# A change to a kernel

A Trainium2 kernel in raw Bass. Each change is traced through the code before it is run; then its result is given, and at the end why.

## The inputs

From the reference program:

~~~python
kernel_name = 'mk_pixart_seq_d2_seqx_r4_0e4c78'
~~~

The reference program's inputs, by name, type and shape:

~~~text
x: float32 [4, 512, 256]
cond_1024: float32 [4, 256]
ctx_1024: float32 [4, 64, 256]
mask_BxS2_bf0: bool [4, 64]
L0_xcond_ada_w: float32 [256, 1536]
L0_xcond_ada_b: float32 [1536]
L0_xcond_qkv_w: float32 [256, 768]
L0_xcond_qkv_b: float32 [768]
L0_xcond_sa_proj_w: float32 [256, 256]
L0_xcond_sa_proj_b: float32 [256]
L0_xcond_q_w: float32 [256, 256]
L0_xcond_q_b: float32 [256]
L0_xcond_kv_w: float32 [256, 512]
L0_xcond_kv_b: float32 [512]
L0_xcond_ca_proj_w: float32 [256, 256]
L0_xcond_ca_proj_b: float32 [256]
L0_xcond_fc1_w: float32 [256, 1024]
L0_xcond_fc1_b: float32 [1024]
L0_xcond_fc2_w: float32 [1024, 256]
L0_xcond_fc2_b: float32 [256]
L1_xcond_W_mod: float32 [256, 1536]
L1_xcond_b_mod: float32 [1536]
L1_xcond_W_qkv: float32 [256, 768]
L1_xcond_b_qkv: float32 [768]
L1_xcond_W_proj: float32 [256, 256]
L1_xcond_b_proj: float32 [256]
L1_xcond_W_qc: float32 [256, 256]
L1_xcond_b_qc: float32 [256]
L1_xcond_W_kvc: float32 [256, 512]
L1_xcond_b_kvc: float32 [512]
L1_xcond_W_cproj: float32 [256, 256]
L1_xcond_b_cproj: float32 [256]
L1_xcond_W_mlp1: float32 [256, 1024]
L1_xcond_b_mlp1: float32 [1024]
L1_xcond_W_mlp2: float32 [1024, 256]
L1_xcond_b_mlp2: float32 [256]
~~~

## The kernel

This version passes the check below. Parts that the changes do not touch are left out, as marked.

~~~python
from contextlib import ExitStack
import concourse.bass as bass
from concourse import mybir
ALU = mybir.AluOpType
ACT = mybir.ActivationFunctionType
AX = mybir.AxisListType
F32 = mybir.dt.float32
BF16 = mybir.dt.bfloat16
U8 = mybir.dt.uint8
P = 128
B, N, D = 4, 512, 256
H, HD = 16, 16
S = 64
DF = 4 * D
TN = N // P
KC = D // P
MC = DF // P
G = 4
NG = H // G
HC = H // KC
EPS = 1e-6
SCALE = float(HD) ** -0.5
Q_TERMS = (0, 0, 1, 1, 0, 2)
K_TERMS = (0, 1, 0, 1, 2, 0)
ROWS = HD * len(Q_TERMS)
QK_ORDER = (0, 2, 1, 3)
AT_PROJ, AT_NORM2, AT_CROSS, AT_CROSS2, AT_CMROW, AT_ATTEND = 4, 8, 24, 26, 28, 32
AT_NORM3, AT_MLP2 = 44, 52
TILES = H * TN
AT_HALF2 = AT_MLP2 + (TILES - AT_MLP2) // TN * 2
QK_AT = (4, 6, 8, 10)
MROW_LAG = 4
LAYER = [
    dict(mod_w="L0_xcond_ada_w", mod_b="L0_xcond_ada_b", qkv_w="L0_xcond_qkv_w", qkv_b="L0_xcond_qkv_b",
# ... lines 35 to 42 left out
GELU = [ACT.Gelu, ACT.Gelu_apprx_tanh]
SHIFT_A, SCALE_A, GATE_A, SHIFT_M, SCALE_M, GATE_M = range(6)
def build(nc, a, out):
    ctx = ExitStack()
    with ctx:
        def sb(name, shape, dt=F32):
            t = ctx.enter_context(nc.sbuf_tensor(name, shape, dt))
            return t[tuple(slice(None) for _ in shape)]
        def sem(name):
            return ctx.enter_context(nc.semaphore(name))
        w_qk = sb("w_qk", [P, KC, 2 * D])
        w_v = sb("w_v", [P, KC, D])
        w_p = sb("w_p", [P, KC, D])
        w_q = sb("w_q", [P, KC, D])
        w_c = sb("w_c", [P, KC, D])
        w_1 = sb("w_1", [P, KC, DF])
        w_2 = sb("w_2", [P, MC, D])
        rows = sb("rows", [P, 5, D])
        b_v, b_p, b_c, b_2, b_cv = (rows[:, i, :] for i in range(5))
# ... lines 62 to 65 left out
        col1 = columns[:, 12:12 + MC]
        cols = columns[:, 12 + MC:]
        colq = sb("colq", [P, 4])
        modc = sb("modc", [P, 12, B])
        gate = sb("gate", [P, B, 2, D])
# ... lines 71 to 75 left out
        xn_b = sb("xn_b", [P, TN, D])
        xt_b = sb("xt_b", [P, KC, N])
# ... lines 78 to 84 left out
        hid = big[:, :, :, :].rearrange("p a b n -> p (a b) n")
# ... lines 86 to 99 left out
        mv = sb("mv", [P, TN, 2])
        rstd = sb("rstd", [P, TN])
        half = sb("half", [P, TN])
        rsum = sb("rsum", [P, TN, G])
        ident = sb("ident", [P, P])
# ... lines 105 to 120 left out
        A = ctx.enter_context(nc.psum_tensor("A", [P, 4, 512], F32))
        R = ctx.enter_context(nc.psum_tensor("R", [P, 2, 512], F32))
        OA = ctx.enter_context(nc.psum_tensor("OA", [P, 512], F32))
        MI = ctx.enter_context(nc.psum_tensor("MI", [P, 512], F32))
# ... lines 125 to 139 left out
        lnv_b = sem("lnv_b")
        lnr_b = sem("lnr_b")
        ln_b = sem("ln_b")
# ... lines 143 to 152 left out
        s_max = sem("s_max")
# ... lines 154 to 166 left out
        ot_full = sem("ot_full")
        ot_ready = sem("ot_ready")
        pj_full = sem("pj_full")
        x1 = sem("x1")
        xg1 = sem("xg1")
        xtb_full = sem("xtb_full")
        xtb_ready = sem("xtb_ready")
        cq_full = sem("cq_full")
# ... lines 175 to 189 left out
        cot_full = sem("cot_full")
        cot_ready = sem("cot_ready")
        cpj_full = sem("cpj_full")
        x2 = sem("x2")
        xg2 = sem("xg2")
        xtc_full = sem("xtc_full")
        xtc_ready = sem("xtc_ready")
        h_full = sem("h_full")
        h_ready = sem("h_ready")
        mo_full = sem("mo_full")
        x3 = sem("x3")
        xg3 = sem("xg3")
# ... lines 202 to 205 left out
        LPE, LACT, LDVE, LPOOL = 8, 3, 9, 7
# ... lines 207 to 214 left out
                def ld(dst, src):
                    e.dma_start(dst, src).then_inc(ld_w, 16)
# ... lines 217 to 237 left out
            def stack_cross_keys(L):
                e.wait_ge(lp_pool, LPOOL * L + 7)
                for c in range(KC):
                    for t, k in enumerate(K_TERMS):
                        e.dma_start(ckst[HD * t:HD * (t + 1), HC * c:HC * (c + 1), :],
                                    cpart[:, k, c, 0:B * S]).then_inc(lp_dma, 16)
            def stack_self(s):
                for i, j in enumerate(QK_ORDER):
                    c, dst, terms = j % 2, (qst, kst)[j // 2], (Q_TERMS, K_TERMS)[j // 2]
                    if s:
                        e.wait_ge(st_full, 32 * (s - 1) + 16 * (c + 1))
                    e.wait_ge(parts, 4 * s + i + 1)
                    for t, k in enumerate(terms):
                        e.dma_start(dst[HD * t:HD * (t + 1), HC * c:HC * (c + 1), :],
                                    part[:, k, j, :]).then_inc(stack[c], 16)
            def max_rows(s, g):
                e.wait_ge(mrow_ready, NG * s + g + 1)
                e.dma_start(qst[ROWS:ROWS + 3, G * g:G * (g + 1), :], mrow[:, g % 2, :]).then_inc(mrd[g], 16)
            def stack_cross(s):
                e.wait_ge(cst_full, NG * s)
                for c in range(KC):
                    e.wait_ge(cparts, KC * s + c + 1)
                    for t, k in enumerate(Q_TERMS):
                        e.dma_start(cqst[HD * t:HD * (t + 1), HC * c:HC * (c + 1), :],
                                    cpart[:, k, c, :]).then_inc(cstack, 16)
            def cross_max_rows(s):
                e.wait_ge(cmrow_ready, s + 1)
                e.dma_start(cqst[ROWS + 1:ROWS + 4, :, :], cmrow[:, :]).then_inc(cmrd, 16)
            def store(s):
                e.wait_ge(x3, 2 * (s + 1))
                e.dma_start(out[s - B].rearrange("(t p) d -> p t d", p=P), x[:, s - B, :, :]).then_inc(st_out, 16)
# ... lines 269 to 292 left out
        NLD = 22 * 16
        @block.gpsimd
        def _(e):
            n = [0]
            def link(ins):
                n[0] += 1
                ins.then_inc(c_pool, 1)
                e.wait_ge(c_pool, n[0])
            def constants():
                e.memset(ident[:, :], 0.0).then_inc(c_pool, 1)
                link(e.memset(identb[:, :], 0.0))
                n[0] += 1
# ... lines 305 to 311 left out
                link(e.memset(cv[0:S, :, :, HD:2 * HD], 1.0))
                link(e.memset(cv[S:P, :, :, 3 * HD:4 * HD], 1.0))
                link(e.memset(kst[ROWS:ROWS + 3, :, :], 1.0))
                link(e.memset(cqst[ROWS:ROWS + 4, :, :], 1.0))
                e.memset(ckst[ROWS:ROWS + 4, :, :], 1.0).then_inc(consts, 1)
                e.wait_ge(consts, 1)
            def power(v, r, vs, rs, target):
                e.wait_ge(vs, target)
                link(e.tensor_scalar(r, v, EPS, 1.0, ALU.add, ALU.mult))
                e.tensor_tensor(r, r, half[:, 0:r.shape[1]], ALU.pow).then_inc(rs, 1)
            def split(f, p0, p1, p2, done):
                link(e.tensor_scalar(p0, f, 1.0, 0.0, ALU.mult, ALU.add))
                link(e.tensor_tensor(f, f, p0, ALU.subtract))
                link(e.tensor_scalar(p1, f, 1.0, 0.0, ALU.mult, ALU.add))
                e.tensor_tensor(p2, f, p1, ALU.subtract).then_inc(done, 1)
            def prepare(L):
                if L:
                    e.wait_ge(cst_full, NG * B * L)
                    pass
                base = LPOOL * L
                if L:
                    e.wait_ge(lp_dve, LDVE * L + 4)
                    link(e.tensor_scalar(rstd[:, 0:2], mv[:, 0:2, 1], EPS, 1.0, ALU.add, ALU.mult))
                    e.tensor_tensor(rstd[:, 0:2], rstd[:, 0:2], half[:, 0:2], ALU.pow).then_inc(lp_pool, 5)
                else:
                    e.memset(rstd[:, 0:2], 1.0).then_inc(lp_pool, 5)
                for c in range(KC):
                    e.wait_ge(lp_act, LACT * L + 2 + c)
                    if L == 0 and c == 0:
                        pass
                    split(ckf[:, c, :], cpart[:, 0, c, 0:B * S], cpart[:, 1, c, 0:B * S], cpart[:, 2, c, 0:B * S], lp_pool)
            def self_parts(s):
                for i, j in enumerate(QK_ORDER):
                    e.wait_ge(qk_evac, 4 * s + i + 1)
                    if i == 0 and s:
                        e.wait_ge(stack0, 192 * s)
                        e.wait_ge(stack1, 192 * s)
                    split(qf[:, i % 2, :], part[:, 0, j, :], part[:, 1, j, :], part[:, 2, j, :], parts)
            def max_parts(s, g):
                e.wait_ge(s_max, 64 * s + 16 * (g + 1))
                if g == 0:
                    e.wait_ge(mrow_full, NG * s)
                f = nmax[:, g, :, :]
                link(e.tensor_scalar(mp[:, g, :, 0, :], f, 1.0, 0.0, ALU.mult, ALU.add))
                link(e.tensor_tensor(nres[:, :, :], f, mp[:, g, :, 0, :], ALU.subtract))
                link(e.tensor_scalar(mp[:, g, :, 1, :], nres[:, :, :], 1.0, 0.0, ALU.mult, ALU.add))
                link(e.tensor_tensor(mp[:, g, :, 2, :], nres[:, :, :], mp[:, g, :, 1, :], ALU.subtract))
                e.tensor_scalar(nres[:, :, :], f, 1.0, 0.0, ALU.mult, ALU.add).then_inc(nmparts, 1)
            def add_bias(s, b_row, gate_row, ready, target, done):
                e.wait_ge(ready, target)
                b = s % B
                if gate_row is not None:
                    link(e.tensor_tensor(gbt[:, :], gate_row, b_row, ALU.mult))
                    b_row = gbt[:, :]
                e.tensor_tensor(x[:, b, :, :], x[:, b, :, :], b_row.unsqueeze(1).broadcast_to([P, TN, D]),
                                ALU.add).then_inc(done, 1)
            constants()
            for L in range(2):
                prepare(L)
                def pre(s):
                    power(mv[:, :, 1], rstd[:, :], lnv_a, lnr_a, s + 1)
                    add_bias(s, b_p, gate[:, s % B, 0, :], ln_a, s + 1, xg1)
                    self_parts(s)
                pre(B * L)
                for g in range(NG):
                    max_parts(B * L, g)
                for s in range(B * L, B * L + B):
                    more = s % B < B - 1
                    if more:
                        pre(s + 1)
                    power(mv[:, :, 1], rstd[:, :], lnv_b, lnr_b, 2 * s + 1)
                    add_bias(s, b_c, None, ln_b, 2 * s + 1, xg2)
                    if more:
                        max_parts(s + 1, 0)
                        max_parts(s + 1, 1)
                    power(mv[:, :, 1], rstd[:, :], lnv_b, lnr_b, 2 * s + 2)
                    add_bias(s, b_2, gate[:, s % B, 1, :], ln_b, 2 * s + 2, xg3)
                    if more:
                        max_parts(s + 1, 2)
                        max_parts(s + 1, 3)
        @block.vector
        def _(e):
            n = [0]
            def link(ins):
                n[0] += 1
                ins.then_inc(c_dve, 1)
                e.wait_ge(c_dve, n[0])
            def statistics(src, vs):
                for t in range(TN):
                    ins = e.bn_stats(stat[:, t, :], src[:, t, :])
                link(ins)
                for t in range(TN):
                    ins = e.bn_aggr(mv[:, t, :], stat[:, t, :])
                ins.then_inc(vs, 1)
            def normalise(src, dst, vs, rs, done, k):
                e.wait_ge(vs, k)
                e.wait_ge(rs, k)
                for t in range(TN):
                    ins = e.tensor_scalar(dst[:, t, :], src[:, t, :], mv[:, t, 0:1], rstd[:, t:t + 1],
                                          ALU.subtract, ALU.mult)
                ins.then_inc(done, 1)
            def prepare(L):
                base = LDVE * L
                n_ = LAYER[L]
# ... lines 416 to 422 left out
                else:
                    e.wait_ge(h_ready, MC * B * L)
                    link(e.memset(ckst[ROWS:ROWS + 1, :, :], 0.0))
                def permute(dst, src):
                    return e.tensor_copy(dst.rearrange("p (j d h) -> p j d h", d=HD, h=HC),
                                         src.rearrange("p (j h d) -> p j d h", d=HD, h=HC))
# ... lines 429 to 435 left out
                if L == 0:
                    link(e.tensor_copy(csT[:, :, :], MI[:, 0:KC * B].rearrange("p (k b) -> p k b", k=KC)))
                    link(e.tensor_copy(csb[:, :, :, :], csT[:, :, :].unsqueeze(3).broadcast_to([P, KC, B, P])))
                e.tensor_copy(columns[:, :], MI[:, 256:256 + 20 + MC]).then_inc(lp_dve, 1)
                e.wait_ge(lp_dve, base + 1)
                link(e.tensor_scalar(colq[:, 0:2], cols[:, 0:2], SCALE, None, ALU.mult))
                e.tensor_scalar(colq[:, 2:4], cols[:, 4:6], SCALE, None, ALU.mult).then_inc(lp_dve, 1)
                e.wait_ge(lp_pe, LPE * L + 2)
                e.tensor_tensor(modc[:, :, :], MI[:, 0:12 * B].rearrange("p (j b) -> p j b", j=12),
# ... lines 445 to 481 left out
            def modulate(full, k, ready, dst, scale, shift, b, src):
                for c in range(KC):
                    e.wait_ge(full, k + c + 1)
                    e.tensor_scalar(dst[:, c, :], src[:, c, :], modc[:, 2 * scale + c, b:b + 1],
                                    modc[:, 2 * shift + c, b:b + 1], ALU.mult, ALU.add).then_inc(ready, 1)
            def pre(s):
                b = s % B
                if s == 0:
                    e.wait_ge(ld_x, 16)
                elif s >= B:
                    e.wait_ge(x3, 2 * (s - B + 1))
                e.wait_ge(xta_full, KC * s)
                statistics(x[:, b, :, :], lnv_a)
                normalise(x[:, b, :, :], xn_a, lnv_a, lnr_a, ln_a, s + 1)
                e.wait_ge(v_full, 2 * s)
                modulate(xta_full, KC * s, xta_ready, xt_a, SCALE_A, SHIFT_A, b, R)
            def values(s):
                e.wait_ge(av_done, 16 * s)
                for i in range(2):
                    e.wait_ge(v_full, 2 * s + i + 1)
                    e.tensor_tensor(vaug[:, 2 * i:2 * i + 2, :, 0:HD],
                                    R[:, i, :].rearrange("p (t h d) -> p t h d", t=2, h=H),
                                    b_v.rearrange("p (h d) -> p h d", h=H).unsqueeze(1).broadcast_to([P, 2, H, HD]),
                                    ALU.add).then_inc(v_ready, 1)
            def maxes(s, m0, m1):
                if s is None:
                    return
                if m0 == 0:
                    e.wait_ge(nmparts, NG * s)
                for m in range(m0, m1):
                    h, t = m // TN, m % TN
                    e.wait_ge(s_full, TILES * s + m + 1)
                    e.tensor_reduce(nmax[:, h // G, t, h % G:h % G + 1], R[:, m % 2, :], AX.X, ALU.max,
                                    negate=True).then_inc(s_max, 1)
            def unnormalised(s, g):
                e.wait_ge(av_done, 16 * s + 4 * (g + 1))
                if g >= 2:
                    e.wait_ge(ut_full, NG * s + g - 1)
                elif s:
                    e.wait_ge(cut_full, NG * s)
                e.tensor_copy(u[:, g % 2, :], OA[:, :]).then_inc(u_ready, 1)
            def out_norm(k, g, ut, on):
                e.wait_ge(ut, k + 1)
                m = MI[:, :].rearrange("p (t j d) -> p t j d", t=TN, j=G)
                link(e.reciprocal(rsum[:, :, :], m[:, :, :, HD]))
                dst = xn_b[:, :, HD * G * g:HD * G * (g + 1)].rearrange("p t (j d) -> p t j d", j=G)
                e.tensor_tensor(dst, m[:, :, :, 0:HD], rsum[:, :, :].unsqueeze(3).broadcast_to([P, TN, G, HD]),
                                ALU.mult).then_inc(on, 1)
            def residual(s, full, xg, xs, gate_row, banks, halves=(0, 1)):
                b = s % B
                e.wait_ge(xg, s + 1)
                for i in halves:
                    e.wait_ge(full, 2 * s + i + 1)
                    y = banks[:, i, :].rearrange("p (t n) -> p t n", t=2)
                    if gate_row is not None:
                        e.wait_ge(xs, 2 * s + i)
                        link(e.tensor_tensor(tmp[:, :, :], y, gate_row.unsqueeze(1).broadcast_to([P, 2, D]), ALU.mult))
                        y = tmp[:, :, :]
                    e.tensor_tensor(x[:, b, 2 * i:2 * i + 2, :], y, x[:, b, 2 * i:2 * i + 2, :], ALU.add).then_inc(xs, 1)
            def split(f, p0, p1, p2, done):
                link(e.tensor_copy(p0, f))
                link(e.tensor_tensor(f, f, p0, ALU.subtract))
                link(e.tensor_copy(p1, f))
                e.tensor_tensor(p2, f, p1, ALU.subtract).then_inc(done, 1)
            def cross_parts(s):
                e.wait_ge(cstack, 192 * s)
                e.wait_ge(lp_dma, 192 * (s // B + 1))
                for c in range(KC):
                    e.wait_ge(cq_evac, KC * s + c + 1)
                    split(qf[:, c, :], cpart[:, 0, c, :], cpart[:, 1, c, :], cpart[:, 2, c, :], cparts)
            def cross_max(s, t0):
                e.wait_ge(cmrow_full, s)
                for t in (t0, t0 + 1):
                    e.wait_ge(cs_full, TN * s + t + 1)
                    i = 2 * (t % 2)
                    e.tensor_reduce(cnmax[:, t, :], A[:, i:i + 2, :].rearrange("p i (h n) -> p (i h) n", n=S),
                                    AX.X, ALU.max, negate=True).then_inc(cs_max, 1)
            def cross_max_parts(s):
                e.wait_ge(cs_max, TN * (s + 1))
                f = cnmax[:, :, :]
                link(e.tensor_copy(cmp_[:, :, 0, :], f))
                link(e.tensor_tensor(cnres[:, :, :], f, cmp_[:, :, 0, :], ALU.subtract))
                link(e.tensor_copy(cmp_[:, :, 1, :], cnres[:, :, :]))
                e.tensor_tensor(cmp_[:, :, 2, :], cnres[:, :, :], cmp_[:, :, 1, :], ALU.subtract).then_inc(cnmparts, 1)
            for L in range(2):
# ... lines 567 to 570 left out
                for s in range(B * L, B * L + B):
                    b = s % B
                    nxt = s + 1 if b < B - 1 else None
                    if nxt is not None:
                        pre(nxt)
                    e.wait_ge(xtc_full, KC * s)
                    for g in range(NG):
                        unnormalised(s, g)
                        out_norm(NG * s + g, g, ut_full, on_ready)
                    maxes(nxt, 0, AT_PROJ)
                    residual(s, pj_full, xg1, x1, gate[:, b, 0, :], A[:, 2:4, :])
                    e.wait_ge(x1, 2 * (s + 1))
                    e.wait_ge(ot_full, KC * (s + 1))
                    statistics(x[:, b, :, :], lnv_b)
                    maxes(nxt, AT_PROJ, AT_NORM2)
                    normalise(x[:, b, :, :], xn_b, lnv_b, lnr_b, ln_b, 2 * s + 1)
                    cross_parts(s)
                    if nxt is not None:
                        values(nxt)
                    maxes(nxt, AT_NORM2, AT_CROSS)
                    cross_max(s, 0)
                    maxes(nxt, AT_CROSS, AT_CROSS2)
                    cross_max(s, 2)
                    cross_max_parts(s)
                    maxes(nxt, AT_CROSS2, AT_ATTEND)
                    e.wait_ge(xtb_full, KC * (s + 1))
                    for g in range(NG):
                        maxes(nxt, AT_ATTEND + 2 * g, AT_ATTEND + 2 * g + 2)
                        out_norm(NG * s + g, g, cut_full, con_ready)
                    residual(s, cpj_full, xg2, x2, None, A[:, 2:4, :])
                    e.wait_ge(x2, 2 * (s + 1))
                    e.wait_ge(cot_full, KC * (s + 1))
                    statistics(x[:, b, :, :], lnv_b)
                    maxes(nxt, AT_ATTEND + 2 * NG, AT_NORM3)
                    normalise(x[:, b, :, :], xn_b, lnv_b, lnr_b, ln_b, 2 * s + 2)
                    e.wait_ge(cpj_full, 2 * (s + 1))
                    modulate(xtc_full, KC * s, xtc_ready, xt_b, SCALE_M, SHIFT_M, b, A)
                    maxes(nxt, AT_NORM3, AT_HALF2)
                    residual(s, mo_full, xg3, x3, gate[:, b, 1, :], A[:, 0:2, :], (0,))
                    maxes(nxt, AT_HALF2, TILES)
                    residual(s, mo_full, xg3, x3, gate[:, b, 1, :], A[:, 0:2, :], (1,))
        @block.scalar
        def _(e):
            def prepare(L):
                if L == 0:
                    e.wait_ge(ld_c, 32)
                    e.activation(cs[:, :], cond[:, :], ACT.Silu).then_inc(lp_act, 1)
                else:
                    e.activation(colq[0:1, 3:4], colq[0:1, 3:4], ACT.Copy) if False else None
                for c in range(KC):
                    e.wait_ge(lp_pe, LPE * L + 7 + c)
                    if c == 0 and L == 0:
                        e.wait_ge(ld_w, NLD)
                    e.activation(ckf[:, c, :], R[:, c, 0:B * S], ACT.Identity, bias=cols[:, 6 + c:7 + c]).then_inc(lp_act, 1 if L == 0 or c == 0 else 2)
            def qk(s, i):
                j = QK_ORDER[i]
                if i == 0:
                    e.wait_ge(lp_dve, LDVE * (s // B) + 2)
                    e.wait_ge(cparts, KC * (s if s % B == 0 else s - 1))
                e.wait_ge(qk_full, 4 * s + i + 1)
                if i >= 2:
                    e.wait_ge(parts, 4 * s + i - 1)
                if j < 2:
                    ins = e.activation(qf[:, i % 2, :], R[:, i % 2, :], ACT.Identity, bias=colq[:, j:j + 1], scale=SCALE)
                else:
                    ins = e.activation(qf[:, i % 2, :], R[:, i % 2, :], ACT.Identity, bias=cols[:, j:j + 1])
                ins.then_inc(qk_evac, 1)
            def row(s, g):
                if s is None:
                    return
                k = NG * s + g
                e.wait_ge(mrow_full, k + 1)
                if k >= 2:
                    e.wait_ge(mrd[(k - 2) % NG], 16 * ((k - 2) // NG + 1))
                e.copy(mrow[:, g % 2, :], R[0:3 * G, 0, :]).then_inc(mrow_ready, 1)
            def exps(s, n):
                if n == 0:
                    e.wait_ge(mo_full, 2 * s)
                    if s % B == 0:
                        e.wait_ge(lp_pe, LPE * (s // B + 1))
                for m in (2 * n, 2 * n + 1):
                    e.wait_ge(st_full, 32 * s + m + 1)
                    if m >= 4:
                        e.wait_ge(av_done, 16 * s + (m - 4) // 2 + 1)
                    e.activation(big[:, m % 4, :, :], A[:, 2 - 2 * (m % 2):4 - 2 * (m % 2), :], ACT.Exp).then_inc(exp_done, 1)
            def copies(full, k, dst, ready, src, free, fk):
                e.wait_ge(free, fk)
                for c in range(KC):
                    e.wait_ge(full, k + c + 1)
                    e.copy(dst[:, c, :], src[:, c, :]).then_inc(ready, 1)
            def cross_q(s, nxt):
                e.wait_ge(parts, 4 * (s + 1 if nxt is None else nxt + 1))
                for c in range(KC):
                    e.wait_ge(cq_full, KC * s + c + 1)
                    e.activation(qf[:, c, :], A[:, 2 + c, :], ACT.Identity, bias=colq[:, 2 + c:3 + c],
                                 scale=SCALE).then_inc(cq_evac, 1)
            def cross(s, nxt):
                e.wait_ge(cmrow_full, s + 1)
                e.wait_ge(cmrd, 16 * s)
                e.copy(cmrow[:, :], MI[0:3 * H, :]).then_inc(cmrow_ready, 1)
                e.wait_ge(av_done, 16 * (s + 1))
                e.wait_ge(ut_full, NG * (s + 1))
                for g in range(NG + 1):
                    if g < NG:
                        e.wait_ge(cst_full, NG * s + g + 1)
                        i = 2 * (g % 2)
                        e.activation(big[:, g, :, :], A[:, i:i + 2, :], ACT.Exp).then_inc(cexp_done, 1)
                    if g:
                        e.wait_ge(cav_done, NG * s + g)
                        if g > 2:
                            e.wait_ge(cut_full, NG * s + g - 2)
                        e.copy(u[:, (g - 1) % 2, :], OA[:, :]).then_inc(cu_ready, 1)
                    if 2 * (g - 1) == 32 + MROW_LAG - AT_ATTEND:
                        row(nxt, 1)
            def gelu(s):
                e.wait_ge(cav_done, NG * (s + 1))
                for m in range(MC):
                    e.wait_ge(h_full, MC * s + m + 1)
                    e.activation(hid[:, m, :], A[:, m % 4, :], GELU[s // B], bias=col1[:, m:m + 1]).then_inc(h_ready, 1)
            for L in range(2):
                prepare(L)
                for i in range(4):
                    qk(B * L, i)
                for g in range(NG - 1):
                    row(B * L, g)
                for s in range(B * L, B * L + B):
                    nxt = s + 1 if s % B < B - 1 else None
                    for n in range(16):
                        exps(s, n)
                        if n == 1:
                            row(s, NG - 1)
                        if nxt is not None and n in QK_AT:
                            qk(nxt, QK_AT.index(n))
                    copies(ot_full, KC * s, xt_b, ot_ready, A, h_full, MC * s)
                    copies(xtb_full, KC * s, xt_b, xtb_ready, A, pj_full, 2 * (s + 1))
                    cross_q(s, nxt)
                    row(nxt, 0)
                    cross(s, nxt)
                    copies(cot_full, KC * s, xt_b, cot_ready, A, cq_full, KC * (s + 1))
                    gelu(s)
                    row(nxt, 2)
        @block.tensor
        def _(e):
            def mm(o, l, r, start=True, stop=True):
                return e.matmul(o, l, r, start=start, stop=stop, skip_group_check=True)
            def prepare(L):
                if L == 0:
                    e.wait_ge(lp_act, 1)
                    e.wait_ge(consts, 1)
                    for k in range(KC):
                        ins = e.transpose(MI[:, k * B:(k + 1) * B], cs[:, k * P:(k + 1) * P], ident[0:B, 0:B])
                else:
                    e.wait_ge(con_ready, NG * B * L)
                    e.wait_ge(c_dve, 0)
                e.wait_ge(ld_w, NLD * (L + 1))
                e.transpose(MI[:, 256:256 + 12 + MC], colr[:, :], ident[0:12 + MC, 0:12 + MC])
                e.wait_ge(lp_cols, L + 1)
                e.transpose(MI[:, 268 + MC:276 + MC], colpp[:, :], ident[0:8, 0:8]).then_inc(lp_pe, 1)
                e.wait_ge(lp_dve, LDVE * L + 1)
                for j in range(12):
                    for k in range(KC):
                        ins = mm(MI[:, j * B:(j + 1) * B], w_mod[:, k, j * P:(j + 1) * P], csT[:, k, :],
                                 k == 0, k == KC - 1)
                ins.then_inc(lp_pe, 1)
                for b in range(B):
                    for i, m in enumerate((GATE_A, GATE_M)):
                        for k in range(KC):
                            ins = mm(A[:, b, i * D:(i + 1) * D], csb[:, k, b, :], w_mod[:, k, m * D:(m + 1) * D],
                                     k == 0, k == KC - 1)
                ins.then_inc(lp_pe, 1)
                e.wait_ge(lp_dve, LDVE * L + 5)
                for k in range(KC):
                    for i in range(2):
                        ins = e.transpose(R[:, k, i * P:(i + 1) * P], cxn[:, i, k * P:(k + 1) * P], ident[:, :])
                ins.then_inc(lp_pe, 1)
                e.wait_ge(lp_dve, LDVE * L + 6)
                for b in range(B):
                    for o in (0, S):
                        for k in range(KC):
                            ins = mm(A[o:o + S, b, 0:D], cxT[:, k, b * S:(b + 1) * S], w_kv[:, k, D:2 * D],
                                     k == 0, k == KC - 1)
                    if b % 2:
                        ins.then_inc(lp_pe, 1)
                for c in range(KC):
                    for k in range(KC):
                        ins = mm(R[:, c, 0:B * S], w_ck[:, k, c * P:(c + 1) * P], cxT[:, k, :],
                                 k == 0, k == KC - 1)
                    ins.then_inc(lp_pe, 1)
            def transposes(src, dst, full):
                for c in range(KC):
                    for t in range(TN):
                        ins = e.transpose(dst[:, c, t * P:(t + 1) * P], src[:, t, c * P:(c + 1) * P], ident[:, :])
                    ins.then_inc(full, 1)
            def rows_out(src, w, dst, full, kc):
                for i in range(2):
                    for t in (2 * i, 2 * i + 1):
                        for k in range(kc):
                            ins = mm(dst[:, i, (t % 2) * D:(t % 2 + 1) * D], src[:, k, t * P:(t + 1) * P], w[:, k, :],
                                     k == 0, k == kc - 1)
                    ins.then_inc(full, 1)
            def norm_rows(s):
                e.wait_ge(ln_a, s + 1)
                e.wait_ge(s_max, TILES * s)
                e.wait_ge(mrow_ready, NG * s)
                if s % B == 0:
                    e.wait_ge(lp_act, LACT * (s // B + 1))
                transposes(xn_a, R, xta_full)
            def qk(s, i):
                e.wait_ge(xta_ready, KC * (s + 1))
                if i >= 2:
                    e.wait_ge(qk_evac, 4 * s + i - 1)
                for k in range(KC):
                    ins = mm(R[:, i % 2, :], w_qk[:, k, QK_ORDER[i] * P:(QK_ORDER[i] + 1) * P], xt_a[:, k, :],
                             k == 0, k == KC - 1)
                ins.then_inc(qk_full, 1)
            def values(s):
                e.wait_ge(qk_evac, 4 * (s + 1))
                if s % B:
                    e.wait_ge(s_max, TILES * s + AT_NORM2)
                rows_out(xt_a, w_v, R, v_full, KC)
            def scores_rows(s, m0, m1):
                if s is None:
                    return
                if m0 == 0:
                    e.wait_ge(qk_evac, 4 * (s + 1))
                if m0 == (AT_NORM2 if s % B else 0):
                    e.wait_ge(v_ready, 2 * (s + 1))
                for m in range(m0, m1):
                    h, t = m // TN, m % TN
                    if m % (TILES // KC) == 0:
                        e.wait_ge(stack[h // HC], 192 * (s + 1))
                    if m >= 2:
                        e.wait_ge(s_max, TILES * s + m - 1)
                    if m % 16 == MROW_LAG and m > 16:
                        max_row(s, m // 16 - 1)
                        e.wait_ge(mrow_ready, NG * s + m // 16)
                    mm(R[:, m % 2, :], qst[0:ROWS, h, t * P:(t + 1) * P], kst[0:ROWS, h, :]).then_inc(s_full, 1)
            def max_row(s, g):
                if g == NG - 1:
                    e.wait_ge(s_max, TILES * (s + 1))
                e.wait_ge(nmparts, NG * s + g + 1)
                for t in range(TN):
                    ins = mm(R[0:3 * G, 0, t * P:(t + 1) * P], mp[:, g, t, :, :].rearrange("p a b -> p (a b)"), identb[:, :])
                ins.then_inc(mrow_full, 1)
            def un_transpose(k, g, ur, ut, free):
                e.wait_ge(ur, k + 1)
                for f, v in free:
                    e.wait_ge(f, v)
                for t in range(TN):
                    ins = e.transpose(MI[:, t * P:(t + 1) * P], u[:, g % 2, t * P:(t + 1) * P], ident[:, :])
                ins.then_inc(ut, 1)
            def attend(s, nxt):
                def st(g, kc):
                    for i in range(2):
                        m = 32 * s + 2 * (4 * g + kc) + i
                        if m % 32 >= 2:
                            e.wait_ge(exp_done, m - 1)
                        elif m % 32 == 1:
                            e.wait_ge(x3, 2 * s)
                        for j in (2 * i, 2 * i + 1):
                            h = G * g + j
                            ins = mm(A[:, (j + 2) % 4, :], kst[0:ROWS + 3, h, kc * P:(kc + 1) * P], qst[0:ROWS + 3, h, :])
                        ins.then_inc(st_full, 1)
                def av(g, kc):
                    e.wait_ge(exp_done, 32 * s + 2 * (4 * g + kc) + 2)
                    if kc == 0:
                        if g:
                            e.wait_ge(u_ready, NG * s + g)
                        else:
                            e.wait_ge(cu_ready, NG * s)
                    for j in range(G):
                        ins = mm(OA[32 * j:32 * j + 32, :], vaug[:, kc, G * g + j, :], big[:, 2 * (kc % 2) + j // 2, j % 2, :],
                                 kc == 0, kc == TN - 1)
                    ins.then_inc(av_done, 1)
# ... lines 845 to 862 left out
                        last = (g, kc)
                av(*last)
                un_transpose(NG * s + NG - 1, NG - 1, u_ready, ut_full, [(on_ready, NG * s + NG - 1)])
            def post_self(s, nxt):
                e.wait_ge(on_ready, NG * (s + 1))
                e.wait_ge(exp_done, 32 * (s + 1))
                transposes(xn_b, A, ot_full)
                scores_rows(nxt, 0, AT_PROJ)
                e.wait_ge(ot_ready, KC * (s + 1))
                rows_out(xt_b, w_p, A[:, 2:4, :], pj_full, KC)
            def cross(s, nxt):
                b = s % B
                scores_rows(nxt, AT_PROJ, AT_NORM2)
                e.wait_ge(ln_b, 2 * s + 1)
                transposes(xn_b, A, xtb_full)
                e.wait_ge(xtb_ready, KC * (s + 1))
                e.wait_ge(x1, 2 * (s + 1))
                for c in range(KC):
                    for k in range(KC):
                        ins = mm(A[:, 2 + c, :], w_q[:, k, c * P:(c + 1) * P], xt_b[:, k, :], k == 0, k == KC - 1)
                    ins.then_inc(cq_full, 1)
                if nxt is not None:
                    values(nxt)
                scores_rows(nxt, AT_NORM2, AT_CROSS)
                e.wait_ge(cstack, 192 * (s + 1))
                e.wait_ge(cq_evac, KC * (s + 1))
                e.wait_ge(lp_dma, 192 * (s // B + 1))
                for t in range(TN):
                    if t == 2:
                        scores_rows(nxt, AT_CROSS, AT_CROSS2)
# ... lines 893 to 907 left out
                def st(g):
                    if g >= 2:
                        e.wait_ge(cexp_done, NG * s + g - 1)
                    for j in range(G):
                        o = S * (j % 2)
                        ins = mm(A[o:o + S, 2 * (g % 2) + j // 2, :], ckst[:, G * g + j, b * S:(b + 1) * S], cqst[:, G * g + j, :])
                    ins.then_inc(cst_full, 1)
                def av(g):
                    e.wait_ge(cexp_done, NG * s + g + 1)
                    if g:
                        e.wait_ge(cu_ready, NG * s + g)
                    else:
                        e.wait_ge(u_ready, NG * (s + 1))
                    for i in range(2):
                        ins = mm(OA[S * i:S * (i + 1), :], cv[:, b, 2 * g + i, :], big[:, g, i, :])
                    ins.then_inc(cav_done, 1)
# ... lines 924 to 927 left out
                    av(g)
                    scores_rows(nxt, AT_ATTEND + 2 * g, AT_ATTEND + 2 * g + 2)
                    un_transpose(NG * s + g, g, cu_ready, cut_full,
                                 [(con_ready, NG * s + g)] if g else [(cmrow_ready, s + 1)])
                e.wait_ge(con_ready, NG * (s + 1))
                e.wait_ge(cexp_done, NG * (s + 1))
                transposes(xn_b, A, cot_full)
                e.wait_ge(cot_ready, KC * (s + 1))
                rows_out(xt_b, w_c, A[:, 2:4, :], cpj_full, KC)
                scores_rows(nxt, AT_ATTEND + 2 * NG, AT_NORM3)
            def mlp(s, nxt):
                e.wait_ge(ln_b, 2 * s + 2)
                transposes(xn_b, A, xtc_full)
                e.wait_ge(xtc_ready, KC * (s + 1))
                e.wait_ge(x2, 2 * (s + 1))
                for m in range(MC):
                    if m >= 4:
                        e.wait_ge(h_ready, MC * s + m - 3)
                    for k in range(KC):
                        ins = mm(A[:, m % 4, :], w_1[:, k, m * P:(m + 1) * P], xt_b[:, k, :], k == 0, k == KC - 1)
                    ins.then_inc(h_full, 1)
                    scores_rows(nxt, AT_NORM3 + m, AT_NORM3 + m + 1)
                e.wait_ge(h_ready, MC * (s + 1))
                for t in range(TN):
                    for k in range(MC):
                        ins = mm(A[:, t // 2, (t % 2) * D:(t % 2 + 1) * D], hid[:, k, t * P:(t + 1) * P], w_2[:, k, :],
                                 k == 0, k == MC - 1)
                    if t % 2:
                        ins.then_inc(mo_full, 1)
                    m = AT_MLP2 + (TILES - AT_MLP2) // TN * t
                    scores_rows(nxt, m, m + (TILES - AT_MLP2) // TN)
# ... lines 959 to 971 left out
_INS = ["x", "cond_1024", "ctx_1024", "mask_BxS2_bf0"] + [n for layer in LAYER for n in layer.values()]
def kernel(**inputs):
# ... lines 974 to 979 left out
    for name in _INS:
        v = _np.ascontiguousarray(inputs[name])
        arrays[f"in_{name}_dram"] = v
        args[name] = nc.dram_tensor(f"in_{name}_dram", v.shape, _mybir.dt.from_np(v.dtype), kind="ExternalInput").ap()
    o = nc.dram_tensor("out_0_dram", (B, N, D), _mybir.dt.float32, kind="ExternalOutput").ap()
# ... lines 985 to 988 left out
~~~

## The check

Each version is built for the chip and then run in the instruction-level simulator with its race detector on. The run must end, and the outputs must be finite and agree with the reference within bounds. A version can fail by a data race, a semaphore race, a deadlock, NaN or inf, wrong values, a read of memory that it has not written, or a refusal by the build. The simulator fills memory that was never written with NaN and refuses most reads of bytes that still belong to an earlier tile.

## Change 1, to the kernel above

~~~diff
--- before.py
+++ after.py
@@ -25,7 +25,7 @@
 ROWS = HD * len(Q_TERMS)
 QK_ORDER = (0, 2, 1, 3)
 AT_PROJ, AT_NORM2, AT_CROSS, AT_CROSS2, AT_CMROW, AT_ATTEND = 4, 8, 24, 26, 28, 32
-AT_NORM3, AT_MLP2 = 44, 52
+AT_HALFQ, AT_NORM3, AT_HALFM, AT_MLP2 = 10, 42, 44, 52
 TILES = H * TN
 AT_HALF2 = AT_MLP2 + (TILES - AT_MLP2) // TN * 2
 QK_AT = (4, 6, 8, 10)
@@ -315,6 +315,10 @@
                 link(e.memset(cqst[ROWS:ROWS + 4, :, :], 1.0))
                 e.memset(ckst[ROWS:ROWS + 4, :, :], 1.0).then_inc(consts, 1)
                 e.wait_ge(consts, 1)
+            def power_halves(k):
+                for i in range(2):
+                    ts = slice(2 * i, 2 * i + 2)
+                    power(mv[:, ts, 1], rstd[:, ts], lnv_b, lnr_b, k + i + 1)
             def power(v, r, vs, rs, target):
                 e.wait_ge(vs, target)
                 link(e.tensor_scalar(r, v, EPS, 1.0, ALU.add, ALU.mult))
@@ -379,13 +383,13 @@
                     more = s % B < B - 1
                     if more:
                         pre(s + 1)
-                    power(mv[:, :, 1], rstd[:, :], lnv_b, lnr_b, 2 * s + 1)
-                    add_bias(s, b_c, None, ln_b, 2 * s + 1, xg2)
+                    power_halves(4 * s)
+                    add_bias(s, b_c, None, ln_b, 4 * s + 2, xg2)
                     if more:
                         max_parts(s + 1, 0)
                         max_parts(s + 1, 1)
-                    power(mv[:, :, 1], rstd[:, :], lnv_b, lnr_b, 2 * s + 2)
-                    add_bias(s, b_2, gate[:, s % B, 1, :], ln_b, 2 * s + 2, xg3)
+                    power_halves(4 * s + 2)
+                    add_bias(s, b_2, gate[:, s % B, 1, :], ln_b, 4 * s + 4, xg3)
                     if more:
                         max_parts(s + 1, 2)
                         max_parts(s + 1, 3)
@@ -396,17 +400,17 @@
                 n[0] += 1
                 ins.then_inc(c_dve, 1)
                 e.wait_ge(c_dve, n[0])
-            def statistics(src, vs):
-                for t in range(TN):
+            def statistics(src, vs, ts=range(TN)):
+                for t in ts:
                     ins = e.bn_stats(stat[:, t, :], src[:, t, :])
                 link(ins)
-                for t in range(TN):
+                for t in ts:
                     ins = e.bn_aggr(mv[:, t, :], stat[:, t, :])
                 ins.then_inc(vs, 1)
-            def normalise(src, dst, vs, rs, done, k):
+            def normalise(src, dst, vs, rs, done, k, ts=range(TN)):
                 e.wait_ge(vs, k)
                 e.wait_ge(rs, k)
-                for t in range(TN):
+                for t in ts:
                     ins = e.tensor_scalar(dst[:, t, :], src[:, t, :], mv[:, t, 0:1], rstd[:, t:t + 1],
                                           ALU.subtract, ALU.mult)
                 ins.then_inc(done, 1)
@@ -578,33 +582,40 @@
                         unnormalised(s, g)
                         out_norm(NG * s + g, g, ut_full, on_ready)
                     maxes(nxt, 0, AT_PROJ)
-                    residual(s, pj_full, xg1, x1, gate[:, b, 0, :], A[:, 2:4, :])
+                    residual(s, pj_full, xg1, x1, gate[:, b, 0, :], A[:, 2:4, :], (0,))
+                    e.wait_ge(x1, 2 * s + 1)
+                    statistics(x[:, b, :, :], lnv_b, (0, 1))
+                    residual(s, pj_full, xg1, x1, gate[:, b, 0, :], A[:, 2:4, :], (1,))
+                    e.wait_ge(ot_full, 2 * (s + 1))
+                    normalise(x[:, b, :, :], xn_b, lnv_b, lnr_b, ln_b, 4 * s + 1, (0, 1))
                     e.wait_ge(x1, 2 * (s + 1))
-                    e.wait_ge(ot_full, KC * (s + 1))
-                    statistics(x[:, b, :, :], lnv_b)
+                    statistics(x[:, b, :, :], lnv_b, (2, 3))
                     maxes(nxt, AT_PROJ, AT_NORM2)
-                    normalise(x[:, b, :, :], xn_b, lnv_b, lnr_b, ln_b, 2 * s + 1)
+                    normalise(x[:, b, :, :], xn_b, lnv_b, lnr_b, ln_b, 4 * s + 2, (2, 3))
+                    maxes(nxt, AT_NORM2, AT_HALFQ)
                     cross_parts(s)
                     if nxt is not None:
                         values(nxt)
-                    maxes(nxt, AT_NORM2, AT_CROSS)
+                    maxes(nxt, AT_HALFQ, AT_CROSS)
                     cross_max(s, 0)
                     maxes(nxt, AT_CROSS, AT_CROSS2)
                     cross_max(s, 2)
                     cross_max_parts(s)
                     maxes(nxt, AT_CROSS2, AT_ATTEND)
-                    e.wait_ge(xtb_full, KC * (s + 1))
+                    e.wait_ge(xtb_full, 2 * (s + 1))
                     for g in range(NG):
                         maxes(nxt, AT_ATTEND + 2 * g, AT_ATTEND + 2 * g + 2)
                         out_norm(NG * s + g, g, cut_full, con_ready)
-                    residual(s, cpj_full, xg2, x2, None, A[:, 2:4, :])
+                    residual(s, cpj_full, xg2, x2, None, A[:, 2:4, :], (0,))
+                    e.wait_ge(x2, 2 * s + 1)
+                    statistics(x[:, b, :, :], lnv_b, (0, 1))
+                    residual(s, cpj_full, xg2, x2, None, A[:, 2:4, :], (1,))
+                    e.wait_ge(cot_full, 2 * (s + 1))
+                    normalise(x[:, b, :, :], xn_b, lnv_b, lnr_b, ln_b, 4 * s + 3, (0, 1))
                     e.wait_ge(x2, 2 * (s + 1))
-                    e.wait_ge(cot_full, KC * (s + 1))
-                    statistics(x[:, b, :, :], lnv_b)
+                    statistics(x[:, b, :, :], lnv_b, (2, 3))
                     maxes(nxt, AT_ATTEND + 2 * NG, AT_NORM3)
-                    normalise(x[:, b, :, :], xn_b, lnv_b, lnr_b, ln_b, 2 * s + 2)
-                    e.wait_ge(cpj_full, 2 * (s + 1))
-                    modulate(xtc_full, KC * s, xtc_ready, xt_b, SCALE_M, SHIFT_M, b, A)
+                    normalise(x[:, b, :, :], xn_b, lnv_b, lnr_b, ln_b, 4 * s + 4, (2, 3))
                     maxes(nxt, AT_NORM3, AT_HALF2)
                     residual(s, mo_full, xg3, x3, gate[:, b, 1, :], A[:, 0:2, :], (0,))
                     maxes(nxt, AT_HALF2, TILES)
@@ -653,11 +664,22 @@
                     if m >= 4:
                         e.wait_ge(av_done, 16 * s + (m - 4) // 2 + 1)
                     e.activation(big[:, m % 4, :, :], A[:, 2 - 2 * (m % 2):4 - 2 * (m % 2), :], ACT.Exp).then_inc(exp_done, 1)
-            def copies(full, k, dst, ready, src, free, fk):
+            def copies(full, k, ready, free, fk):
                 e.wait_ge(free, fk)
-                for c in range(KC):
-                    e.wait_ge(full, k + c + 1)
-                    e.copy(dst[:, c, :], src[:, c, :]).then_inc(ready, 1)
+                for i in range(2):
+                    h = slice(i * N // 2, (i + 1) * N // 2)
+                    e.wait_ge(full, k + i + 1)
+                    e.copy(xt_b[:, :, h], A[:, 0:KC, h]).then_inc(ready, 1)
+            def modulated(s):
+                e.wait_ge(cpj_full, 2 * (s + 1))
+                for i in range(2):
+                    h = slice(i * N // 2, (i + 1) * N // 2)
+                    e.wait_ge(xtc_full, 2 * s + i + 1)
+                    for c in range(KC):
+                        ins = e.activation(xt_b[:, c, h], A[:, c, h], ACT.Identity,
+                                           bias=modc[:, 2 * SHIFT_M + c, s % B:s % B + 1],
+                                           scale=modc[:, 2 * SCALE_M + c, s % B:s % B + 1])
+                    ins.then_inc(xtc_ready, 1)
             def cross_q(s, nxt):
                 e.wait_ge(parts, 4 * (s + 1 if nxt is None else nxt + 1))
                 for c in range(KC):
@@ -686,7 +708,7 @@
                 e.wait_ge(cav_done, NG * (s + 1))
                 for m in range(MC):
                     e.wait_ge(h_full, MC * s + m + 1)
-                    e.activation(hid[:, m, :], A[:, m % 4, :], GELU[s // B], bias=col1[:, m:m + 1]).then_inc(h_ready, 1)
+                    e.activation(hid[:, m, :], A[:, (m + 2) % 4, :], GELU[s // B], bias=col1[:, m:m + 1]).then_inc(h_ready, 1)
             for L in range(2):
                 prepare(L)
                 for i in range(4):
@@ -701,12 +723,13 @@
                             row(s, NG - 1)
                         if nxt is not None and n in QK_AT:
                             qk(nxt, QK_AT.index(n))
-                    copies(ot_full, KC * s, xt_b, ot_ready, A, h_full, MC * s)
-                    copies(xtb_full, KC * s, xt_b, xtb_ready, A, pj_full, 2 * (s + 1))
+                    copies(ot_full, 2 * s, ot_ready, h_full, MC * s)
+                    copies(xtb_full, 2 * s, xtb_ready, pj_full, 2 * (s + 1))
                     cross_q(s, nxt)
                     row(nxt, 0)
                     cross(s, nxt)
-                    copies(cot_full, KC * s, xt_b, cot_ready, A, cq_full, KC * (s + 1))
+                    copies(cot_full, 2 * s, cot_ready, cq_full, KC * (s + 1))
+                    modulated(s)
                     gelu(s)
                     row(nxt, 2)
         @block.tensor
@@ -761,8 +784,15 @@
                     for t in range(TN):
                         ins = e.transpose(dst[:, c, t * P:(t + 1) * P], src[:, t, c * P:(c + 1) * P], ident[:, :])
                     ins.then_inc(full, 1)
-            def rows_out(src, w, dst, full, kc):
+            def transpose_half(src, i, full):
+                for c in range(KC):
+                    for t in (2 * i, 2 * i + 1):
+                        ins = e.transpose(A[:, c, t * P:(t + 1) * P], src[:, t, c * P:(c + 1) * P], ident[:, :])
+                ins.then_inc(full, 1)
+            def rows_out(src, w, dst, full, kc, ready=None, target=0):
                 for i in range(2):
+                    if ready is not None:
+                        e.wait_ge(ready, target + i + 1)
                     for t in (2 * i, 2 * i + 1):
                         for k in range(kc):
                             ins = mm(dst[:, i, (t % 2) * D:(t % 2 + 1) * D], src[:, k, t * P:(t + 1) * P], w[:, k, :],
@@ -786,14 +816,14 @@
             def values(s):
                 e.wait_ge(qk_evac, 4 * (s + 1))
                 if s % B:
-                    e.wait_ge(s_max, TILES * s + AT_NORM2)
+                    e.wait_ge(s_max, TILES * s + AT_HALFQ)
                 rows_out(xt_a, w_v, R, v_full, KC)
             def scores_rows(s, m0, m1):
                 if s is None:
                     return
                 if m0 == 0:
                     e.wait_ge(qk_evac, 4 * (s + 1))
-                if m0 == (AT_NORM2 if s % B else 0):
+                if m0 == (AT_HALFQ if s % B else 0):
                     e.wait_ge(v_ready, 2 * (s + 1))
                 for m in range(m0, m1):
                     h, t = m // TN, m % TN
@@ -866,24 +896,29 @@
             def post_self(s, nxt):
                 e.wait_ge(on_ready, NG * (s + 1))
                 e.wait_ge(exp_done, 32 * (s + 1))
-                transposes(xn_b, A, ot_full)
+                for i in range(2):
+                    transpose_half(xn_b, i, ot_full)
                 scores_rows(nxt, 0, AT_PROJ)
-                e.wait_ge(ot_ready, KC * (s + 1))
-                rows_out(xt_b, w_p, A[:, 2:4, :], pj_full, KC)
+                rows_out(xt_b, w_p, A[:, 2:4, :], pj_full, KC, ot_ready, 2 * s)
             def cross(s, nxt):
                 b = s % B
                 scores_rows(nxt, AT_PROJ, AT_NORM2)
-                e.wait_ge(ln_b, 2 * s + 1)
-                transposes(xn_b, A, xtb_full)
-                e.wait_ge(xtb_ready, KC * (s + 1))
-                e.wait_ge(x1, 2 * (s + 1))
-                for c in range(KC):
-                    for k in range(KC):
-                        ins = mm(A[:, 2 + c, :], w_q[:, k, c * P:(c + 1) * P], xt_b[:, k, :], k == 0, k == KC - 1)
-                    ins.then_inc(cq_full, 1)
+                for i in range(2):
+                    e.wait_ge(ln_b, 4 * s + i + 1)
+                    transpose_half(xn_b, i, xtb_full)
+                    if i == 0:
+                        scores_rows(nxt, AT_NORM2, AT_HALFQ)
+                    e.wait_ge(xtb_ready, 2 * s + i + 1)
+                    e.wait_ge(x1, 2 * (s + 1))
+                    h = slice(i * N // 2, (i + 1) * N // 2)
+                    for c in range(KC):
+                        for k in range(KC):
+                            ins = mm(A[:, 2 + c, h], w_q[:, k, c * P:(c + 1) * P], xt_b[:, k, h], k == 0, k == KC - 1)
+                        if i:
+                            ins.then_inc(cq_full, 1)
                 if nxt is not None:
                     values(nxt)
-                scores_rows(nxt, AT_NORM2, AT_CROSS)
+                scores_rows(nxt, AT_HALFQ, AT_CROSS)
                 e.wait_ge(cstack, 192 * (s + 1))
                 e.wait_ge(cq_evac, KC * (s + 1))
                 e.wait_ge(lp_dma, 192 * (s // B + 1))
@@ -931,22 +966,32 @@
                                  [(con_ready, NG * s + g)] if g else [(cmrow_ready, s + 1)])
                 e.wait_ge(con_ready, NG * (s + 1))
                 e.wait_ge(cexp_done, NG * (s + 1))
-                transposes(xn_b, A, cot_full)
-                e.wait_ge(cot_ready, KC * (s + 1))
-                rows_out(xt_b, w_c, A[:, 2:4, :], cpj_full, KC)
+                for i in range(2):
+                    transpose_half(xn_b, i, cot_full)
+                rows_out(xt_b, w_c, A[:, 2:4, :], cpj_full, KC, cot_ready, 2 * s)
                 scores_rows(nxt, AT_ATTEND + 2 * NG, AT_NORM3)
             def mlp(s, nxt):
-                e.wait_ge(ln_b, 2 * s + 2)
-                transposes(xn_b, A, xtc_full)
-                e.wait_ge(xtc_ready, KC * (s + 1))
-                e.wait_ge(x2, 2 * (s + 1))
-                for m in range(MC):
-                    if m >= 4:
-                        e.wait_ge(h_ready, MC * s + m - 3)
+                for i in range(2):
+                    e.wait_ge(ln_b, 4 * s + i + 3)
+                    transpose_half(xn_b, i, xtc_full)
+                    if i == 0:
+                        scores_rows(nxt, AT_NORM3, AT_HALFM)
+                    e.wait_ge(xtc_ready, 2 * s + i + 1)
+                    e.wait_ge(x2, 2 * (s + 1))
+                    h = slice(i * N // 2, (i + 1) * N // 2)
+                    for m in range(4):
+                        for k in range(KC):
+                            ins = mm(A[:, (m + 2) % 4, h], w_1[:, k, m * P:(m + 1) * P], xt_b[:, k, h],
+                                     k == 0, k == KC - 1)
+                        if i:
+                            ins.then_inc(h_full, 1)
+                for m in range(4, MC):
+                    e.wait_ge(h_ready, MC * s + m - 3)
                     for k in range(KC):
-                        ins = mm(A[:, m % 4, :], w_1[:, k, m * P:(m + 1) * P], xt_b[:, k, :], k == 0, k == KC - 1)
+                        ins = mm(A[:, (m + 2) % 4, :], w_1[:, k, m * P:(m + 1) * P], xt_b[:, k, :], k == 0, k == KC - 1)
                     ins.then_inc(h_full, 1)
-                    scores_rows(nxt, AT_NORM3 + m, AT_NORM3 + m + 1)
+                    m_ = AT_HALFM + (AT_MLP2 - AT_HALFM) // 4 * (m - 4)
+                    scores_rows(nxt, m_, m_ + (AT_MLP2 - AT_HALFM) // 4)
                 e.wait_ge(h_ready, MC * (s + 1))
                 for t in range(TN):
                     for k in range(MC):
~~~

### Trace

1. Hunks in diff order.
 - Constants: adds `AT_HALFQ=10`, `AT_HALFM=44`; `AT_NORM3` goes from 44 to 42.
 - Pool: `power_halves` runs `power` on `mv`/`rstd` tiles 0:2, then 2:4. `lnv_b`, `lnr_b`, `ln_b` now count 4 per sample.
 - Vector: `statistics` and `normalise` take tile subsets; residuals are split by half; `modulate` for the MLP leaves; score maxima move.
 - Scalar: `copies` goes by column half over banks A0 and A1 together; `modulated` writes `xt_b` from A0/A1 and `modc`; `gelu` reads bank `(m+2)%4`.
 - Tensor: `transpose_half` writes half of the columns of A0 and A1; `rows_out` waits per half; `cross` and `mlp` go by halves.
 - Score slots: `values` and `scores_rows` use 10 in place of 8; the MLP score positions change.

2. Norm counters. For s=0, the vector queue increments `lnv_b` to 1 (tiles 0,1) and 2 (tiles 2,3), then 3 and 4 after the cross residual. Pool waits for 1, 2, then `ln_b` 2, then 3, 4 and `ln_b` 4. Normalisation uses k = 1, 2, 3, 4. At s=3 the values are 13 to 16, and layer 1 starts at 17. One engine produces each of these semaphores, so no count can be met by a stranger. `half[:, 0:r.shape[1]]` becomes `[P,2]`, matching `rstd[:, ts]`.

3. Could Pool's `add_bias` into `x` overlap a reader of old `x`? It waits for `ln_b` at `4*s+2` (later `4*s+4`), which is the second half's normalisation, and the first half's precedes it in the FIFO vector queue. The following `residual` waits for `xg`. The first statistics of a pair wait for `x1` (later `x2`) at 2s+1 and read tiles 0,1 only; the second wait for 2(s+1). Closed.

4. `mv`, `rstd`, `stat`: statistics on tiles 2,3 touch neither slice used by `normalise(..., (0, 1))`. Pool rewrites `rstd[:, 0:2]` only after the next `lnv_b` increment, which the vector queue issues behind the previous normalisation. `lnr_b` at k covers the write before the read.

5. `xn_b` reuse: tiles 0,1 are overwritten after `e.wait_ge(ot_full, 2 * (s + 1))`, so both transposed halves have been read. The cross output waits for `xtb_full` at 2(s+1), the third normalisation for `cot_full` at 2(s+1), and the next sample's `out_norm` for `xtc_full` at 2(s+1). These counts fit two increments per sample.

6. Score schedule, any sample with a successor. PE in `cross` issues rows 4 to 7, transposes half 0, then rows 8 and 9. Row 9 needs `s_max` at TILES*nxt+8. Vector reaches 8 in `maxes(nxt, AT_PROJ, AT_NORM2)` before the second normalisation, so nothing is circular. `values` needs 10, given by `maxes(nxt, AT_NORM2, AT_HALFQ)` ahead of `cross_parts`. Rows from 10 wait for `v_ready`, matching the vector order.
 In the MLP, rows 42 and 43 need `s_max` 41 and 42, both available after `maxes` up to 42, before the fourth normalisation. Then m=4..7 issue 44-45, 46-47, 48-49, 50-51; row 52 starts the output loop as before. The max rows at 20, 36, 52 keep their places. No deadlock shows.

7. `modulated`: are its operands legal and written? Input is PSUM, output SBUF, and scale and bias are `[P,1]` slices of `modc`; ACTIVATE takes both as per-partition pointers. `modc` comes from the vector queue in `prepare`, whose later work feeds `ln_b`, then PE, then `xtc_full`. Layer 1's rewrite follows `e.wait_ge(h_ready, MC * B * L)`, after the last layer-0 read. `xt_b` is free because of `cpj_full` at 2(s+1). Part of `prepare` is left out; the printed lines suffice for this.

8. MLP banks. m=0,1 go to A2, A3, m=2,3 to A0, A1. For i=0, m=2 writes A0 half 0 only after `xtc_ready` 2s+1, so Scalar has finished reading. For i=1, the transposes write half 1 of A0/A1, and matmuls follow `xtc_ready` 2s+2. A `start` clears the bank's bits but not data, and half 0 is already complete, so it survives. For m=4, bank 2 is reused after `h_ready` MC*s+1, which is the read of m=0; m=7 uses bank 1 after m=3's read. `gelu` uses the same mapping. Sound.

9. `cross`, query part: half 0 is transposed into A0/A1, then `e.wait_ge(xtb_ready, 2 * s + i + 1)` holds PE until Scalar's copy has ended, and only then does half 1 go into the same banks. Matmuls into A2/A3 are behind `x1` 2(s+1). `cq_full` rises only at i=1. Clean.

10. `post_self` has the same transposes but another shape:
 `for i in range(2):`
 `    transpose_half(xn_b, i, ot_full)`
 There is no wait between i=0 and i=1. Half 0 writes A0 and A1 columns 0:256 and its last transpose increments `ot_full` to 2s+1. PE continues with four more transposes into A0 and A1 columns 256:512. Scalar's `copies` waits for `ot_full` at 2s+1, then runs `e.copy(xt_b[:, :, h], A[:, 0:KC, h])`, reading columns 0:256 of both banks, all 128 partitions.

11. Does anything order that read after half 1's transposes? Its other wait is `h_full` at MC*s, already 0 for s=0. PE's `ot_ready` wait comes later, inside `rows_out`. So Scalar reads A0/A1 while PE may write them. Bytes are disjoint: column 255 ends at byte 1024 of each 2048-byte bank. The PSUM page of the Trainium skill, however, says a TensorE write and a ScalarE read in the same bank and 32-partition quadrant collide even at disjoint columns, and asks for guarding by bank and quadrant. The earlier code raised its semaphore per `c`, so Scalar read A0 while PE wrote A1; that separation is gone.

12. Does the overlap happen in time? After half 0 raises the semaphore, PE has four 128-column fp32 transposes left, with no wait, and Scalar's only remaining wait has just been met. An overlap is likely on ordinary schedules, from sample 0. The end of `cross` repeats it with `cot_full`: `cq_full` is long satisfied and the two transposed halves are again back to back.

13. Remaining places: `rows_out` writes A2 then A3 while Scalar copies half 1 from A0/A1, distinct banks; `residual` half 0 reads A2 only after `pj_full` 2s+1, while PE writes A3. These hold.

14. Weighing: counters, score order, buffer reuse and `modulated` all close. The one open pair is PE's second-half transposes against Scalar's first-half copy in banks A0/A1, first at `ot_full` for sample 0, again at `cot_full`. Values would likely be right if only bytes were compared, so the doubt lies in whether the check counts the shared bank. The forecast is a PSUM bank conflict reported as a data race.

Verdict before the run: it fails with a data race (chance of passing: 27 in 100).

### Result

The version failed with a data race.

~~~text
PsumBankConflict: PSUM bank conflict (core 0): Activation READ(A) and the earlier PE WRITE(A) both use PSUM bank 0, partitions 0-31, and nothing orders them: the earlier instruction is PE instruction #338 and engine Activation is only synchronized with PE instructions through #336.
Prior Instruction I-6078 :  PE Matmult out=[dt.float32@A_set+384:[[2048, 128], [1, 128]]] in=[dt.float32@ident_set:[[128, 128], [1, 128]], dt.float32@xn_b_set+768:[[1024, 128], [1, 128]]] start_tensor_calc=True stop_tensor_calc=True is_transpose=True tile_size=(128, 128) tile_position=(0, 0) 
Current Instruction I-4226 : ACT TensorCopy wait:S[ot_full]>=1 out=[dt.float32@xt_b_set:[[1024, 128], [512, 2], [1, 256]]] in=[dt.float32@A_set:[[2048, 128], [512, 2], [1, 256]]]  update:S[ot_ready]++1
~~~

## Trying a fix

Step 11 found it: `wait:S[ot_full]>=1` is sample 0's half-0 copy, synchronised through PE #336; PE #338 writes `A_set+384`, bank 0, c=0, t=3 of half 1. PE must await the first `ot_ready` before half 1; step 12's `cot_full` twin needs `cot_ready` likewise.

~~~diff
--- before.py
+++ after.py
@@ -898,4 +898,6 @@
                 e.wait_ge(exp_done, 32 * (s + 1))
                 for i in range(2):
+                    if i:
+                        e.wait_ge(ot_ready, 2 * s + 1)
                     transpose_half(xn_b, i, ot_full)
                 scores_rows(nxt, 0, AT_PROJ)
@@ -968,4 +970,6 @@
                 e.wait_ge(cexp_done, NG * (s + 1))
                 for i in range(2):
+                    if i:
+                        e.wait_ge(cot_ready, 2 * s + 1)
                     transpose_half(xn_b, i, cot_full)
                 rows_out(xt_b, w_c, A[:, 2:4, :], cpj_full, KC, cot_ready, 2 * s)
~~~

Each new wait places Scalar's first-half read of A0 and A1 before PE's second-half writes there. That copy needs only the first `ot_full` or `cot_full` increment and an earlier `h_full` or `cq_full`, so no cycle forms, and both ready counts stay at two per sample. Half-1 copies overlap only writes to A2 and A3. The remaining risk is a second fault hidden behind the first, in the moved score slots or the MLP halves; both recount cleanly. Chance of passing: 88 in 100.

The patched version passed the check.

The run confirms the two waits pass together; `cot_full`'s was not tested alone, and the patched version was not run on a chip. They cure the fault, giving up the overlap of half-0 copies with half-1 transposes. The cause's "must await" is too strong: one bank per half would also separate them. The forecast's "only writes to A2 and A3" is false: `scores_rows(nxt, 0, AT_PROJ)` writes R, and A3 waits for the second ready count.

## Why change 1 failed

The deciding rule comes from the Trainium skill's PSUM page: two engines must not access one bank and quadrant together, even at disjoint columns. The original `transposes` raised its semaphore after each bank `c`, and `copies` read that bank only.

A chip would be harmed whenever the accesses overlap: that page reports `PSUM_COLLISION` and mostly wrong data for colliding reads.

The trace in hindsight. The forecast was right. One sentence of step 4 is too narrow: Pool also rewrites `rstd[:, 0:2]` in `pre`, after `lnv_a` and not `lnv_b`; the vector queue raises `lnv_a` behind the previous normalisation too, so the step's conclusion stands. Pool's `prepare` writes that slice as well, in layer 1 after a wait for `lp_dve`, whose vector increments are partly left out. Step 13 lets A3 be written during the half-1 copy, but `rows_out` holds i=1 until that copy's ready count; its conclusion stands as well. Steps 10 and 11 decided the case. The message settles step 14's doubt, "whether the check counts the shared bank".

The second site, `cot_full` at the end of `cross` (step 12), was not run to a failure; the printed code gives the same unordered pair there, and the patched version orders it with its own wait. Step 12's "likely on ordinary schedules" is a timing guess; the report needs only the missing order. Step 7 rests partly on left-out lines of `prepare`.

To carry over. When a PSUM hand-over is re-split from one bank per signal to column pieces of shared banks, check whether the producer's next piece writes a bank and 32-partition quadrant that the consumer of the first piece may still be reading; disjoint columns do not separate any two of TensorE, ScalarE and VectorE.
